# A change to a kernel

A Trainium2 kernel in raw Bass. Each change is traced through the code before it is run; then its result is given, and at the end why.

## The inputs

From the reference program:

~~~python
kernel_name = 'mk_decoder_postln_d1_seqx_r8_43f6bc'
~~~

The reference program's inputs, by name, type and shape:

~~~text
x: float32 [8, 56, 256]
ctx_2048: float32 [8, 1500, 256]
itok_BxS_0_1023: int32 [8, 56]
L0_attn_Wqkv: float32 [768, 256]
L0_attn_Wproj: float32 [256, 256]
L0_xattn_W_kvc: float32 [256, 64]
L0_xattn_W_dq: float32 [256, 96]
L0_xattn_W_uq: float32 [96, 2048]
L0_xattn_W_qr: float32 [96, 1024]
L0_xattn_W_uk: float32 [64, 2048]
L0_xattn_W_kr: float32 [64, 64]
L0_xattn_W_uv: float32 [64, 2048]
L0_xattn_W_o: float32 [2048, 256]
L0_ffn_w1: float32 [1024, 256]
L0_ffn_g1: float32 [256]
L0_ffn_w2: float32 [1024, 256]
L0_ffn_g2: float32 [256]
L0_ffn_w3: float32 [256, 1024]
L0_ffn_g3: float32 [1024]
~~~

## The kernel

This version passes the check below. Parts that the changes do not touch are left out, as marked.

~~~python
from contextlib import ExitStack
import numpy as np
import concourse.bass as bass
from concourse import mybir
ALU = mybir.AluOpType
ACT = mybir.ActivationFunctionType
AXX = mybir.AxisListType.X
F32 = mybir.dt.float32
BF16 = mybir.dt.bfloat16
I32 = mybir.dt.int32
P = 128
B, S, E = 8, 56, 256
N = B * S
EC = E // P
SP = 64
RT, R = 4, 2 * S
NH, HD = 16, 16
HH = NH // 2
NG = RT * 2
VW = 2 * HD + 2
XH, XD, XC, XQ, XR = 16, 128, 64, 96, 64
XP = XH // 2
BH, HN = B // 2, N // 2
QI = 12
LK, LOOKBACK = 1500, 8
WIN = 128
KT, NKT = 125, 12
F = 1024
NEG = -1e30
MAGIC = 12582912.0
LN_EPS, RMS_EPS = 1e-5, 1e-8
C_ID, C_QC, C_QS, C_KC, C_KS, C_IO, C_CB = 0, 128, 184, 240, 368, 496, 624
C_END = C_CB + S
HMASK = C_END
C_ALL = HMASK + HH
# ... lines 36 to 54 left out
def decoder(nc, x, ctx_kv, seg, wqkv, wproj, w_kvc, w_dq, w_uq, w_qr, w_uk, w_kr, w_uv, w_o,
            w1, g1, w2, g2, w3, g3, const, kcos, ksin, kiota, out):
    with ExitStack() as stack:
        def sb(name, shape, dt=F32):
            return stack.enter_context(nc.sbuf_tensor(name, shape, dt))
        def sem(name):
            return stack.enter_context(nc.semaphore(name))
        bank = [stack.enter_context(nc.psum_tensor(f"bank{i}", [P, 512], F32)) for i in range(8)]
# ... lines 63 to 69 left out
        def carve(block, sizes):
            at, pieces = 0, {}
            for name, cols in sizes:
                pieces[name] = block[:, at:at + cols]
                at += cols
            return pieces
        lower = sb("lower", [P, 13696])
        A = carve(lower, [("wqkv_n", 6 * E), ("wproj_n", EC * E), ("xt", EC * B * SP), ("wqkv_t", EC * 3 * E), ("kt", EC * B * SP),
# ... lines 78 to 92 left out
        C = carve(lower, [("wt", 8 * E), ("x1t", EC * N), ("qct", N), ("t2", 4 * N), ("xprob", 3 * 4 * WIN), ("xpt", 2 * 4 * R), ("ctxt", XP * N)])
# ... lines 94 to 156 left out
        wtot = sb("wtot", [P, 3])
        wmean = sb("wmean", [P, 3])
        weps = sb("weps", [P, 3])
        winv = sb("winv", [P, 3])
        wone = sb("wone", [P, 2, 3])
# ... lines 162 to 164 left out
        D = carve(stage, [("junk", F), ("th", F), ("hg", 2 * F), ("hraw", 2 * F),
# ... lines 166 to 182 left out
        s_vp, s_v, s_sc, s_sub, s_exp, s_ptp, s_pt = (sem(n) for n in ("s_vp", "s_v", "s_sc", "s_sub", "s_exp", "s_ptp", "s_pt"))
        s_av, s_attn, s_atp, s_at, s_y, s_res, s_ln = (sem(n) for n in ("s_av", "s_attn", "s_atp", "s_at", "s_y", "s_res", "s_ln"))
        s_var, s_rstd = ([sem(f"{n}{i}") for i in range(3)] for n in ("s_var", "s_rstd"))
        s_up, s_ue = sem("s_up"), sem("s_ue")
        s_wabs, s_winv, s_wtanh, s_wrnd, s_watan, s_wln = (sem(n) for n in ("s_wabs", "s_winv", "s_wtanh", "s_wrnd", "s_watan", "s_wln"))
# ... lines 188 to 217 left out
        def _(sp):
            def load(dst, src, s, **kw):
                sp.dma_start(dst, src, **kw).then_inc(s, 16)
# ... lines 221 to 237 left out
            load(wo_n, w_o.rearrange("(h d) e -> d h e", d=XD), s_wo)
            sp.wait_ge(s_ue, 8)
            load(wn[0][:, :, :], w1.rearrange("(o p) e -> p o e", p=P), s_w[0])
            load(wn[1][:, :, :], w2.rearrange("(o p) e -> p o e", p=P), s_w[1])
            sp.wait_ge(s_ue, 16)
            load(wn[2][:, :, :], w3.rearrange("(o p) e -> p o e", p=P), s_w[2])
            load(g12[:, 0, :], g1.rearrange("(o e) -> o e", o=1).broadcast_to([R, E]), s_g)
# ... lines 245 to 249 left out
            with sp.If(outside > 0):
                sp.wait_ge(s_ue, UNITS)
                sp.wait_ge(s_qf, XP)
                sp.wait_ge(s_krope, 1)
# ... lines 254 to 264 left out
            for s in s_out:
                sp.wait_ge(s, 16 * RT // 2)
        @block.tensor
        def _(pe):
            mm = nc.tensor.matmul
            def turn(dst, src, eye):
                return nc.tensor.transpose(dst, src, eye)
            def turn4(dst, blocks, eye):
                for i, src in enumerate(blocks):
                    n = src.shape[0]
                    last = turn(dst[0:src.shape[1], i * n:(i + 1) * n], src, eye[0:n, 0:n])
                return last
            def turn8(dst, blocks):
                for i, src in enumerate(blocks):
                    last = turn(dst[:, i * P:(i + 1) * P], src, identb[:, :])
                return last
            def unit(u):
                o = bank[unit_bank(u)]
                if u < 2:
                    pe.wait_ge(s_v, 16)
                elif u == 23:
                    pe.wait_ge(s_sub, NG)
                else:
                    pe.wait_ge(s_ue, u - 1)
                if u < 4:
                    if u == 0:
                        pe.wait_ge(s_uq, 16)
                    last = turn4(o, [uq_n[:, (4 * u + i) * XD:(4 * u + i + 1) * XD] for i in range(4)], ident)
                elif u < 8:
                    if u == 4:
                        pe.wait_ge(s_ukuv, 32)
                    last = turn4(o, [ukuv_n[:, (4 * (u - 4) + i) * XD:(4 * (u - 4) + i + 1) * XD] for i in range(4)], ident)
                elif u < 10:
                    if u == 8:
                        pe.wait_ge(s_ue, 8)
                    for i in range(8):
                        h = 8 * (u - 8) + i
# ... lines 302 to 306 left out
                elif u == 11:
                    pe.wait_ge(s_ue, 11)
                    for c in range(EC):
                        last = mm(o[:, c * P:(c + 1) * P], wkvct[:, c * P:(c + 1) * P],
# ... lines 311 to 315 left out
                elif u < 18:
                    if u == 16:
                        pe.wait_ge(s_ue, 16)
                    h = u - 16
                    for c in range(EC):
# ... lines 321 to 364 left out
            def scores(g):
                t, hf = g // 2, g % 2
                o = bank[6 + g % 2]
                if g == 0:
                    pe.wait_ge(s_qk, 4)
                    pe.wait_ge(s_idb, 4)
                if g < 2:
                    pe.wait_ge(s_kblk, g + 1)
                else:
                    pe.wait_ge(s_sub, g - 1)
                mm(o[:, 0:HH * S], identq[:, :], causal[:, :].unsqueeze(1).broadcast_to([SP, HH, S]), start=True, stop=False)
                for a in range(2):
                    last = mm(o[a * SP:(a + 1) * SP, 0:HH * S], qt[:, hf, 2 * t + a, :], kblk[:, t, hf, a, :, :].rearrange("p h s -> p (h s)"), start=False, stop=True)
                last.then_inc(s_sc, 1)
            def prob_turn(g):
                pe.wait_ge(s_exp, g + 1)
                if g >= 2:
                    pe.wait_ge(s_pt, g - 1)
                turn4(bank[g % 2], [prob[:, g % 2, 2 * i:2 * i + 2, :].rearrange("p h s -> p (h s)") for i in range(4)], ident).then_inc(s_ptp, 1)
            def values(g):
                t, hf = g // 2, g % 2
                pe.wait_ge(s_pt, g + 1)
                if g == 0:
                    pe.wait_ge(s_v, 16)
                if hf == 0 and t >= 1:
                    pe.wait_ge(s_attn, t)
                for i in range(4):
                    for a in range(2):
                        last = mm(bank[2][a * SP:(a + 1) * SP, (4 * hf + i) * VW:(4 * hf + i + 1) * VW], probt[:, g % 2, i, a * SP:(a + 1) * SP],
                                  vblk[:, 2 * t + a, 4 * hf + i, :], start=True, stop=True)
                last.then_inc(s_av, 1)
            def attn_turn(t):
                pe.wait_ge(s_attn, t + 1)
                for c in range(EC):
                    last = turn(bank[3][:, c * P:(c + 1) * P], attn[:, t % 2, c * HH:(c + 1) * HH, :].rearrange("p h d -> p (h d)"), ident)
                last.then_inc(s_atp, 1)
            def project(t):
                pe.wait_ge(s_at, t + 1)
                if t >= 1:
                    pe.wait_ge(s_res, t)
                for c in range(EC):
                    last = mm(bank[3][0:R, E:2 * E], attnt[:, c, t * R:(t + 1) * R], wproj_t[:, c, :], start=(c == 0), stop=(c == EC - 1))
                last.then_inc(s_y, 1)
            def latent(f, x_bank, q_bank):
                for t in (2 * f, 2 * f + 1):
                    pe.wait_ge(s_ln, t + 1)
                    for c in range(EC):
                        last = turn(x_bank[:, c * HN + (t - 2 * f) * R:c * HN + (t - 2 * f + 1) * R], x1[:, t, c * P:(c + 1) * P], ident[0:R, 0:R])
                last.then_inc(s_x1tp, 1)
                pe.wait_ge(s_x1t, f + 1)
                pe.wait_ge(s_wdq, 16)
                for c in range(EC):
                    last = mm(q_bank[0:XQ, 0:HN], wdq_n[:, c, :], x1t[:, f, c, :], start=(c == 0), stop=(c == EC - 1))
                last.then_inc(s_qcp, 1)
            def query(i):
                f, pp, kind = i // QI, i % QI // 3, i % 3
                if i % QI == 0:
                    pe.wait_ge(s_qc, f + 1)
                    pe.wait_ge(s_qr, 2)
                if i == QI + 2:
                    pe.wait_ge(s_ue, UNITS)
                back = 2 if i < QI + 2 else 4 if i >= QI + 4 else 0
                if back and i >= 2:
                    pe.wait_ge(s_qi, i - back + 1)
                o = bank[query_bank(i)]
                for j in range(2):
                    if kind == 0:
                        w = wqs[:, 4 * pp + 2 * j:4 * pp + 2 * j + 2, :].rearrange("q h r -> q (h r)")
                    else:
                        w = wqa[:, 4 * pp + 2 * (kind - 1) + j, :]
                    last = mm(o[:, j * HN:(j + 1) * HN], w, qct[:, f * HN:(f + 1) * HN], start=True, stop=True)
                last.then_inc(s_qp, 1)
            scores(0)
            for g in range(NG + 3):
                if g + 1 < NG:
                    scores(g + 1)
                if g < NG:
                    mid = max(SPREAD[g], SPREAD[g + 1] - 1)
                    for u in range(SPREAD[g], mid):
                        unit(u)
                    prob_turn(g)
                    for u in range(mid, SPREAD[g + 1]):
                        unit(u)
                if 0 <= g - 1 < NG:
                    values(g - 1)
                if g >= 4 and g % 2 == 0:
                    project((g - 4) // 2)
                if g >= 3 and g % 2 == 1:
                    attn_turn((g - 3) // 2)
                if g == QSTART:
                    pe.wait_ge(s_ue, 23)
                    latent(0, bank[4], bank[5])
                    unit(23)
                if g >= QSTART:
                    for i in range(QSPREAD[g - QSTART], QSPREAD[g - QSTART + 1]):
                        query(i)
                for h in FFN_HALVES.get(g, ()):
                    unit(24 + h)
            pe.wait_ge(s_pt, NG)
            latent(1, bank[0], bank[1])
            for i in range(QI, 2 * QI):
                query(i)
            def context_out(t, downs):
                pe.wait_ge(s_xo, 2 * t + 2)
                if downs:
                    pe.wait_ge(s_r3, downs)
                if t >= 1:
                    pe.wait_ge(s_xres, t)
                for p in range(XP):
                    last = mm(bank[7][0:R, 0:E], ctxt[:, p, t * R:(t + 1) * R], wvo[:, p, :], start=(p == 0), stop=(p == XP - 1))
                last.then_inc(s_xy, 1)
            def turn_x(t, turned):
# ... lines 477 to 479 left out
                if t == 0:
                    pe.wait_ge(s_ue, UNITS)
                else:
                    pe.wait_ge(s_xqt, t)
# ... lines 484 to 489 left out
            def up(t, hf):
                k = 2 * t + hf
                if hf == 0:
                    pe.wait_ge(s_xqt, t + 1)
                if k >= 1:
                    pe.wait_ge(s_h, k)
                for g in range(2):
                    for c in range(EC):
                        last = mm(bank[1 + 2 * g][0:R, :], xqt[:, t % 2, g, c, :], wt[g][:, c, hf * 512:(hf + 1) * 512], start=(c == 0), stop=(c == EC - 1))
                last.then_inc(s_uv, 1)
            def turn_h(t, turned):
                pe.wait_ge(s_xqt, turned)
                pe.wait_ge(s_hq, t + 1)
                ob = bank[6][:, :].bitcast(BF16)
                for a in range(2):
                    if 2 * t + a >= 1:
                        pe.wait_ge(s_hqt, 2 * t + a)
                    for k in range(4):
                        last = turn(ob[:, (4 + k) * R:(5 + k) * R], hq[:, t % 2, (4 * a + k) * P:(4 * a + k + 1) * P], identb[0:R, 0:R])
                    last.then_inc(s_hqp, 1)
            def down(t, outs):
                pe.wait_ge(s_xres, outs)
                pe.wait_ge(s_hqt, 2 * t + 2)
                if t >= 1:
                    pe.wait_ge(s_r3, t)
                for k in range(8):
                    last = mm(bank[7][0:R, E:2 * E], hqt[:, k, :], wt[2][:, k, :], start=(k == 0), stop=(k == 7))
                last.then_inc(s_y3, 1)
            pe.wait_ge(s_flag, 1)
            outside = pe.value_load(flag[0:1, 0:1])
            with pe.If(outside > 0):
                pe.wait_ge(s_qi, 2 * QI)
                pe.wait_ge(s_ue, UNITS)
                with pe.Fori(0, B) as b:
                    with pe.Fori(0, NKT) as t:
# ... lines 525 to 576 left out
                def xturn(k):
                    pe.wait_ge(s_xnorm, k + 1)
                    if k >= 1:
                        pe.wait_ge(s_xpt, k)
                    for i in range(4):
                        last = turn(bank[0][:, i * R:(i + 1) * R], xprob[:, k % 3, i, :], ident[0:R, 0:R])
                    last.then_inc(s_xptp, 1)
                def xvalues(k):
                    b, hf = k // 2, k % 2
                    pe.wait_ge(s_xpt, k + 1)
                    if hf == 0 and b >= 1:
                        pe.wait_ge(s_xo, b)
                    for a in range(2):
                        last = mm(bank[2][a * XC:(a + 1) * XC, hf * 4 * S:(hf + 1) * 4 * S], vx[:, b, :], xpt[:, k % 2, :, a * S:(a + 1) * S], start=True, stop=True)
                    last.then_inc(s_xop, 1)
# ... lines 592 to 611 left out
        def _(act):
            def copy(dst, src, scale=1.0):
                return nc.scalar.activation(dst, src, ACT.Copy, scale=scale)
            def unit(u):
                o = bank[unit_bank(u)]
                act.wait_ge(s_up, u + 1)
                if u < 4:
                    last = copy(uq_t[:, 4 * u:4 * u + 4, :].rearrange("p h k -> p (h k)"), o[:, 0:4 * XQ])
                elif u < 8:
                    last = copy(ukuv_t[:, 4 * (u - 4):4 * (u - 4) + 4, :].rearrange("p h k -> p (h k)"), o[:, :])
                elif u < 10:
                    last = copy(wqa[:, 8 * (u - 8):8 * (u - 8) + 8, 0:XC], o[0:XQ, :].rearrange("p (h k) -> p h k", h=8))
                elif u == 10:
                    last = copy(wkvct[:, :], o[0:XC, 0:E])
                elif u == 11:
                    ob = o[:, 0:E].rearrange("p (c k) -> p c k", c=EC)
                    copy(wk1[:, :, XC:P], ob[:, :, 0:XR])
                    last = copy(wk2[:, :, XC:P], ob[:, :, XR:2 * XR])
                elif u < 16:
                    last = copy(kv_t[:, :, :, :].rearrange("p c b k -> p (c b k)")[:, 512 * (u - 12):512 * (u - 11)], o[:, :])
                elif u < 18:
                    if u == 16:
                        act.wait_ge(s_qr, 2)
                    h = 4 * (u - 16)
                    copy(ka[:, h:h + 4, :].rearrange("p b k -> p (b k)"), o[:, :])
                    copy(kb[XC:XC + XR // 2, h:h + 4, :].rearrange("p b k -> p (b k)"), o[XC + XR // 2:P, :])
                    last = copy(kb[XC + XR // 2:P, h:h + 4, :].rearrange("p b k -> p (b k)"), o[XC:XC + XR // 2, :])
                elif u == 18:
                    last = copy(vx[:, :, :].rearrange("p b k -> p (b k)"), o[:, :])
                elif u < 23:
                    act.wait_ge(s_flag, 1)
                    last = copy(wvo[:, 2 * (u - 19):2 * (u - 19) + 2, :].rearrange("p h e -> p (h e)"), o[:, :])
                elif u == 23:
                    last = copy(wtot[:, :], o[:, 0:3])
                else:
                    j, h = (u - 24) // 2, (u - 24) % 2
                    ob = o[:, :].bitcast(BF16)
                    if j < 2:
                        last = copy(wt[j][:, :, h * 512:(h + 1) * 512], ob.rearrange("p (c f) -> p c f", c=EC))
                    else:
                        last = copy(wt[2][:, :, h * P:(h + 1) * P], ob.rearrange("p (k e) -> p k e", k=8))
                last.then_inc(s_ue, 1)
            def sum_w(j):
                act.wait_ge(s_w[j], 16)
                if j:
                    act.wait_ge(s_wabs, j)
                nc.scalar.activation(junk_w, wn[j][:, :, :].rearrange("p a b -> p (a b)"), ACT.Abs, accum_out=wsum[:, j:j + 1]).then_inc(s_wabs, 1)
            def tanh_w(v):
                if v == 0:
                    act.wait_ge(s_winv, 1)
                half = wn[v // 2][:, :, :].rearrange("p a b -> p (a b)")[:, v % 2 * F:(v % 2 + 1) * F]
                nc.scalar.activation(half, half, ACT.Tanh, scale=winv[:, v // 2:v // 2 + 1]).then_inc(s_wtanh, 1)
            for k in range(3):
                act.wait_ge(s_wtp, k + 1)
# ... lines 666 to 668 left out
            for m in range(4):
                act.wait_ge(s_qkp, m + 1)
                d = (qt, kt)[m // 2][:, m % 2, :, :].rearrange("p b s -> p (b s)")
                copy(d, bank[(6, 7, 0, 1)[m]][:, :], HD ** -0.5 if m < 2 else 1.0).then_inc(s_qk, 1)
            act.wait_ge(s_zero, 2)
            for t in range(RT):
                act.wait_ge(s_vp, t + 1)
                for a in range(2):
                    src = bank[2 + t][a * SP:a * SP + S, 0:E].rearrange("p (h q d) -> p q h d", h=HH, q=2)
                    for q in range(2):
                        copy(vblk[q * SP:q * SP + S, 2 * t + a, :, q * HD:(q + 1) * HD], src[:, q, :, :]).then_inc(s_v, 1)
            def take_latent(f, x_bank, q_bank):
                act.wait_ge(s_x1tp, f + 1)
                copy(x1t[:, f, :, :].rearrange("p c n -> p (c n)"), x_bank[:, 0:2 * HN]).then_inc(s_x1t, 1)
                act.wait_ge(s_qcp, f + 1)
                copy(qct[:, f * HN:(f + 1) * HN], q_bank[0:XQ, 0:HN]).then_inc(s_qc, 1)
            for g in range(NG):
                act.wait_ge(s_sub, g + 1)
                if g >= 2:
                    act.wait_ge(s_ptp, g - 1)
                nc.scalar.activation(prob[:, g % 2, :, 0:S], srel[:, g % 2, :, :], ACT.Exp).then_inc(s_exp, 1)
                for u in range(SPREAD[g], SPREAD[g + 1]):
                    unit(u)
                if g in (4, 5, 6):
                    sum_w(g - 4)
                if g == min(QSTART, NG - 1):
                    take_latent(0, bank[4], bank[5])
            unit(23)
            tanh_w(0)
            tanh_w(1)
            for v in range(6):
                unit(24 + v)
                if v + 2 < 6:
                    tanh_w(v + 2)
            take_latent(1, bank[0], bank[1])
            act.wait_ge(s_wln, 1)
            nc.scalar.activation(wone[:, 0, :], wone[:, 1, :], ACT.Ln).then_inc(s_watan, 1)
            nc.scalar.activation(segm[:, :], mhalf[0:1, :], ACT.Exp)
            def square_x(t):
                act.wait_ge(s_ln, RT + t + 1)
                if t >= 1:
                    act.wait_ge(s_sq, t)
                nc.scalar.activation(junk[:, 0:E], x2[:, t, :], ACT.Square, accum_out=fs[:, t, 0:1]).then_inc(s_sq, 1)
            def take_x(t):
                act.wait_ge(s_xqp, t + 1)
                if t >= 2:
                    act.wait_ge(s_uv, 2 * (t - 1))
                copy(xqt[:, t % 2, :, :, :].rearrange("p g c s -> p (g c s)"), bank[6][:, :].bitcast(BF16)[:, 0:4 * R]).then_inc(s_xqt, 1)
            def gate(k):
                act.wait_ge(s_uv, k + 1)
                act.wait_ge(s_f, k // 2 + 1)
                if k >= 2:
                    act.wait_ge(s_h, k - 1)
                nc.scalar.activation(th[:, k % 2, :], bank[1][0:R, :], ACT.Tanh, scale=fs[:, k // 2, 14:15]).then_inc(s_th, 1)
            def square_h(k):
                t, hf = k // 2, k % 2
                act.wait_ge(s_h, k + 1)
                if k:
                    act.wait_ge(s_hsq, k)
                nc.scalar.activation(junk[:, 512:1024], hraw[:, t % 2, hf * 512:(hf + 1) * 512], ACT.Square, accum_out=fs[:, t, 16 + hf:17 + hf]).then_inc(s_hsq, 1)
            def take_h(t):
                for a in range(2):
                    act.wait_ge(s_hqp, 2 * t + a + 1)
                    if t >= 1 and a == 0:
                        act.wait_ge(s_y3, t)
                    copy(hqt[:, 4 * a:4 * a + 4, :].rearrange("p k s -> p (k s)"), bank[6][:, :].bitcast(BF16)[:, 4 * R:8 * R]).then_inc(s_hqt, 1)
# ... lines 735 to 789 left out
        def _(v):
            steps = [0]
            def link(ins):
                steps[0] += 1
                ins.then_inc(s_dve, 1)
                v.wait_ge(s_dve, steps[0])
            def turned_prob(g):
                v.wait_ge(s_ptp, g + 1)
                if g >= 2:
                    v.wait_ge(s_av, g - 1)
                nc.vector.tensor_copy(probt[:, g % 2, :, :].rearrange("p h k -> p (h k)"), bank[g % 2][:, :]).then_inc(s_pt, 1)
            def row_stats(n, t, r):
                link(nc.vector.bn_stats(stats[:, :], r))
                link(nc.vector.bn_aggr(mv[:, n, t, :], stats[:, :]))
                nc.vector.tensor_scalar(veps[:, n, t:t + 1], mv[:, n, t, 1:2], LN_EPS, None, ALU.add).then_inc(s_var[n], 1)
            def normal(n, t, r, dst, done):
                v.wait_ge(s_rstd[n], t + 1)
                nc.vector.tensor_scalar(dst, r, mv[:, n, t, 0:1], rstd[:, n, t:t + 1], ALU.subtract, ALU.mult).then_inc(done, 1)
            v.wait_ge(s_zero, 3)
# ... lines 809 to 816 left out
            def soft(g):
                v.wait_ge(s_sc, g + 1)
                s = bank[6 + g % 2][:, 0:HH * S].rearrange("p (h s) -> p h s", h=HH)
                link(nc.vector.tensor_reduce(smax[:, g % 2, :], s, AXX, ALU.max))
                if g >= 2:
                    v.wait_ge(s_exp, g - 1)
                nc.vector.tensor_tensor(srel[:, g % 2, :, :], s, smax[:, g % 2, :].unsqueeze(2).broadcast_to([P, HH, S]), ALU.subtract).then_inc(s_sub, 1)
            def normalise(t):
                v.wait_ge(s_av, 2 * t + 2)
                o = bank[2][:, 0:HH * VW].rearrange("p (h w) -> p h w", h=HH)
                link(nc.vector.reciprocal(orec[:, :, :], o[:, :, 2 * HD:VW]))
                if t >= 2:
                    v.wait_ge(s_atp, t - 1)
                nc.vector.tensor_tensor(attn[:, t % 2, :, :].rearrange("p (h q) d -> p h q d", q=2), o[:, :, 0:2 * HD].rearrange("p h (q d) -> p h q d", q=2),
                                        orec[:, :, :].unsqueeze(3).broadcast_to([P, HH, 2, HD]), ALU.mult).then_inc(s_attn, 1)
            def attn_turned(t):
                v.wait_ge(s_atp, t + 1)
                nc.vector.tensor_copy(attnt[:, :, t * R:(t + 1) * R].rearrange("p c (a s) -> p c a s", a=2),
                                      bank[3][:, 0:E].rearrange("p (c a s) -> p c a s", c=EC, a=2)[:, :, :, 0:S]).then_inc(s_at, 1)
            def add1(t):
                v.wait_ge(s_y, t + 1)
                nc.vector.tensor_tensor(res[:, t % 2, :], bank[3][0:R, E:2 * E], xn[:, t, :], ALU.add).then_inc(s_res, 1)
                v.wait_ge(s_res, t + 1)
                row_stats(0, t, res[:, t % 2, :])
            def norm1(t):
                normal(0, t, res[:, t % 2, :], x1[:, t, :], s_ln)
            qcos = cst[:, C_QC:C_QC + S].unsqueeze(1).unsqueeze(1).broadcast_to([P, 2, BH, S])
            qsin = cst[:, C_QS:C_QS + S].unsqueeze(1).unsqueeze(1).broadcast_to([P, 2, BH, S])
            def query(i):
                f, pp, kind = i // QI, i % QI // 3, i % 3
                v.wait_ge(s_qp, i + 1)
                o = bank[query_bank(i)][:, 0:2 * HN].rearrange("p (j b s) -> p j b s", j=2, b=BH)
                if kind == 0:
                    n = i // 3
                    if n >= 2:
                        v.wait_ge(s_qf, n - 1)
                    for q in range(2):
                        rows = slice(q * XR, (q + 1) * XR)
                        last = nc.vector.tensor_tensor(t2[XR:P, n % 2, :, :, q, :], o[rows, :, :, :], qsin[rows, :, :, :], ALU.mult)
                else:
                    last = nc.vector.tensor_tensor(qf[:, f, 2 * pp + kind - 1, :, :, :].rearrange("p b q s -> p q b s"), o, qcos, ALU.mult)
                last.then_inc(s_qi, 1)
            def round_w(h):
                if h == 0:
                    v.wait_ge(s_krope, 1)
                if h >= 2:
                    v.wait_ge(s_up, 24 + h - 1)
                v.wait_ge(s_wtanh, h + 1)
                nc.vector.tensor_scalar(wrnd[:, h % 2, :], wn[h // 2][:, :, :].rearrange("p a b -> p (a b)")[:, h % 2 * F:(h % 2 + 1) * F],
                                        MAGIC, MAGIC, ALU.add, ALU.subtract).then_inc(s_wrnd, 1)
            soft(0)
            for g in range(NG + 3):
                if g + 1 < NG:
                    soft(g + 1)
                if g < NG:
                    turned_prob(g)
                if g >= 5 and g % 2 == 1:
                    norm1((g - 5) // 2)
                if g >= 3 and g % 2 == 1:
                    normalise((g - 3) // 2)
                if g >= 4 and g % 2 == 0:
                    add1((g - 4) // 2)
                if g >= 3 and g % 2 == 1:
                    attn_turned((g - 3) // 2)
                if g >= QSTART:
                    for i in range(QSPREAD[g - QSTART], QSPREAD[g - QSTART + 1]):
                        query(i)
                if g == 2:
                    v.wait_ge(s_seg, 48)
                    link(nc.vector.tensor_scalar(segc[:, :], segr[:, :], -(WIN - 1) / 2.0, None, ALU.add))
                    link(nc.vector.tensor_tensor(segc[:, :], segc[:, :], segc[:, :], ALU.mult))
                    link(nc.vector.tensor_reduce(segm[:, :], segc[:, :], AXX, ALU.max))
                    nc.vector.tensor_scalar(flag[:, :], segm[:, :], (WIN / 2.0) ** 2 - WIN / 4.0, None, ALU.is_gt).then_inc(s_flag, 1)
                if g == NG - 1:
                    v.wait_ge(s_ue, 24)
                    link(nc.vector.tensor_scalar(wmean[:, :], wtot[:, :], 1.0 / (F * E), None, ALU.mult))
                    link(nc.vector.tensor_scalar(weps[:, :], wmean[:, :], RMS_EPS, None, ALU.add))
                    nc.vector.reciprocal(winv[:, :], weps[:, :]).then_inc(s_winv, 1)
                    link(nc.vector.tensor_scalar(wone[:, 0, :], wmean[:, :], -1.0, 1.0, ALU.mult, ALU.add))
                    link(nc.vector.reciprocal(wone[:, 0, :], wone[:, 0, :]))
                    link(nc.vector.tensor_scalar(wone[:, 1, :], wmean[:, :], 1.0, None, ALU.add))
                    nc.vector.tensor_tensor(wone[:, 1, :], wone[:, 1, :], wone[:, 0, :], ALU.mult).then_inc(s_wln, 1)
                for h in FFN_HALVES.get(g, ()):
                    round_w(h)
            norm1(RT - 1)
            for i in range(QI, 2 * QI):
                query(i)
            def add2(t):
                v.wait_ge(s_xy, t + 1)
                nc.vector.tensor_tensor(res[:, t % 2, :], bank[7][0:R, 0:E], x1[:, t, :], ALU.add).then_inc(s_xres, 1)
                v.wait_ge(s_xres, t + 1)
                row_stats(1, t, res[:, t % 2, :])
            def norm2(t):
                normal(1, t, res[:, t % 2, :], x2[:, t, :], s_ln)
            def scale_x(t):
                f = fs[:, t, :]
                if t == 0:
                    v.wait_ge(s_g, 48)
                v.wait_ge(s_ln, RT + t + 1)
                link(nc.vector.tensor_tensor(xg[:, :, :], x2[:, t, :].unsqueeze(1).broadcast_to([R, 2, E]), g12[:, :, :], ALU.mult))
                nc.vector.tensor_reduce(f[:, 2:4], xg[:, :, :], AXX, ALU.max, apply_absolute_value=True).then_inc(s_xg, 1)
            def quant_x(t):
                f = fs[:, t, :]
# ... lines 920 to 930 left out
                if t >= 2:
                    v.wait_ge(s_xqp, t - 1)
                nc.vector.tensor_scalar(xq[:, t % 2, :, :], xg[:, :, :], MAGIC, None, ALU.subtract).then_inc(s_xq, 1)
                v.wait_ge(s_xq, t + 1)
                link(nc.vector.scalar_tensor_tensor(f[:, 10:12], f[:, 4:6], 1.0 / 127.0, watan[0:R, 0:2], ALU.mult, ALU.mult))
                nc.vector.tensor_scalar(f[:, 14:15], f[:, 10:11], 0.5, None, ALU.mult).then_inc(s_f, 1)
                link(nc.vector.scalar_tensor_tensor(f[:, 15:16], f[:, 10:11], 0.5, f[:, 11:12], ALU.mult, ALU.mult))
            def hidden(k):
                t, hf = k // 2, k % 2
                v.wait_ge(s_th, k + 1)
                if t >= 2:
                    v.wait_ge(s_hg, 2 * (t - 1))
                    v.wait_ge(s_hsq, 2 * (t - 1))
                link(nc.vector.scalar_tensor_tensor(th[:, k % 2, :], th[:, k % 2, :], 1.0, bank[1][0:R, :], ALU.add, ALU.mult))
                nc.vector.tensor_tensor(hraw[:, t % 2, hf * 512:(hf + 1) * 512], th[:, k % 2, :], bank[3][0:R, :], ALU.mult).then_inc(s_h, 1)
            def max_h(t):
                f = fs[:, t, :]
                v.wait_ge(s_hsq, 2 * t + 2)
                link(nc.vector.tensor_tensor(f[:, 19:20], f[:, 16:17], f[:, 17:18], ALU.add))
                link(nc.vector.tensor_tensor(f[:, 20:21], f[:, 15:16], f[:, 15:16], ALU.mult))
                link(nc.vector.scalar_tensor_tensor(f[:, 19:20], f[:, 19:20], 1.0 / F, f[:, 20:21], ALU.mult, ALU.mult))
                nc.vector.tensor_scalar(f[:, 21:22], f[:, 19:20], RMS_EPS, None, ALU.add).then_inc(s_ms, 1)
                v.wait_ge(s_hg, 2 * t + 2)
                link(nc.vector.tensor_reduce(f[:, 18:19], hg[:, t % 2, :], AXX, ALU.max, apply_absolute_value=True))
            def quant_h(t):
                f = fs[:, t, :]
                v.wait_ge(s_rr3, t + 1)
                link(nc.vector.tensor_tensor(f[:, 23:24], f[:, 22:23], f[:, 15:16], ALU.mult))
                link(nc.vector.tensor_scalar(f[:, 24:25], f[:, 18:19], f[:, 23:24], 1e-4, ALU.mult, ALU.max))
                link(nc.vector.reciprocal(f[:, 25:26], f[:, 24:25]))
                link(nc.vector.tensor_scalar(f[:, 26:27], f[:, 25:26], f[:, 23:24], 127.0, ALU.mult, ALU.mult))
                link(nc.vector.scalar_tensor_tensor(f[:, 27:28], f[:, 24:25], 1.0 / 127.0, watan[0:R, 2:3], ALU.mult, ALU.mult))
                link(nc.vector.tensor_scalar(hg[:, t % 2, :], hg[:, t % 2, :], f[:, 26:27], MAGIC, ALU.mult, ALU.add))
                if t >= 2:
                    v.wait_ge(s_hqp, 2 * (t - 1))
                nc.vector.tensor_scalar(hq[:, t % 2, :], hg[:, t % 2, :], MAGIC, None, ALU.subtract).then_inc(s_hq, 1)
            def add3(t):
                v.wait_ge(s_y3, t + 1)
                nc.vector.scalar_tensor_tensor(r3[:, t % 2, :], bank[7][0:R, E:2 * E], fs[:, t, 27:28], x2[:, t, :], ALU.mult, ALU.add).then_inc(s_r3, 1)
                v.wait_ge(s_r3, t + 1)
                row_stats(2, t, r3[:, t % 2, :])
            def norm3(t):
                if t >= 2:
                    v.wait_ge(s_out[t % 2], 16 * (t // 2))
                normal(2, t, r3[:, t % 2, :], yout[:, t % 2, :], s_yo)
# ... lines 976 to 1037 left out
            with v.Else():
                def xmaxima(k):
                    v.wait_ge(s_xs, k + 1)
                    if k >= 3:
                        v.wait_ge(s_xexp, k - 2)
                    nc.vector.tensor_reduce(xmax[:, k % 3, :], bank[4 + k % 2][0:R, :].rearrange("p (h k) -> p h k", h=4), AXX, ALU.max, negate=True).then_inc(s_xmax, 1)
                def xrecip(k):
                    v.wait_ge(s_xexp, k + 1)
                    if k >= 3:
                        v.wait_ge(s_xnorm, k - 2)
                    nc.vector.reciprocal(xrec[:, k % 3, :], xsum[:, k % 3, :]).then_inc(s_xrec, 1)
                def xturned(k):
                    v.wait_ge(s_xptp, k + 1)
                    if k >= 2:
                        v.wait_ge(s_xop, k - 1)
                    nc.vector.tensor_copy(xpt[:, k % 2, :, :].rearrange("p h k -> p (h k)"), bank[0][:, 0:4 * R]).then_inc(s_xpt, 1)
# ... lines 1054 to 1080 left out
        def _(g):
# ... lines 1082 to 1106 left out
                            segf[0:S, :].unsqueeze(2).broadcast_to([S, B, WIN]), ALU.subtract).then_inc(s_pool, 1)
            g.wait_ge(s_pool, 5)
            g.tensor_tensor(dist[:, :, :], dist[:, :, :], dist[:, :, :], ALU.mult).then_inc(s_pool, 1)
            g.wait_ge(s_pool, 6)
            g.tensor_scalar(xmask[:, :, :], dist[:, :, :], LOOKBACK ** 2 / 4.0, NEG, ALU.is_gt, ALU.mult).then_inc(s_mask, 1)
            def root(n, t):
                g.wait_ge(s_var[n], t + 1)
                g.tensor_tensor(rstd[:, n, t:t + 1], veps[:, n, t:t + 1], mhalf[:, :], ALU.pow).then_inc(s_rstd[n], 1)
            root(0, 0)
            root(0, 1)
            g.wait_ge(s_rstd[0], 2)
            g.wait_ge(s_ue, 18)
            kc = cst[XC:P, C_KC:C_KC + WIN].unsqueeze(1).broadcast_to([XR, B, WIN])
            ks = cst[XC:P, C_KS:C_KS + WIN].unsqueeze(1).broadcast_to([XR, B, WIN])
            g.tensor_tensor(ka[XC:P, :, :], ka[XC:P, :, :], kc, ALU.mult).then_inc(s_pool, 1)
            g.tensor_tensor(kb[XC:P, :, :], kb[XC:P, :, :], ks, ALU.mult).then_inc(s_pool, 1)
            g.wait_ge(s_pool, 8)
            g.tensor_tensor(ka[XC:P, :, :], ka[XC:P, :, :], kb[XC:P, :, :], ALU.add).then_inc(s_krope, 1)
            g.wait_ge(s_krope, 1)
            root(0, 2)
            g.wait_ge(s_rstd[0], RT - 1)
            for n in range(2 * QI // 3):
                if n == QI // 3:
                    g.wait_ge(s_qf, n)
                    root(0, 3)
                    g.wait_ge(s_rstd[0], RT)
                g.wait_ge(s_qi, 3 * n + 3)
                rope = qf[XR:P, n // 4, 2 * (n % 4):2 * (n % 4) + 2, :, :, :].rearrange("p h b q s -> p (h b q s)")
                g.tensor_tensor(rope, rope, t2[XR:P, n % 2, :, :, :, :].rearrange("p h b q s -> p (h b q s)"), ALU.add).then_inc(s_qf, 1)
            g.wait_ge(s_qf, XP)
            def rms_x(t):
                f = fs[:, t, :]
                g.wait_ge(s_sq, t + 1)
                g.tensor_scalar(f[:, 12:13], f[:, 0:1], 1.0 / E, RMS_EPS, ALU.mult, ALU.add).then_inc(s_pool, 1)
                g.wait_ge(s_pool, 9 + t)
                g.tensor_tensor(f[:, 1:2], f[:, 12:13], mhalf[:, :], ALU.pow).then_inc(s_rr, 1)
            def gain_h(k):
                t, cols = k // 2, slice((k % 2) * 512, (k % 2 + 1) * 512)
                g.wait_ge(s_h, k + 1)
                if t == 0:
                    g.wait_ge(s_g, 48)
                if t >= 2:
                    g.wait_ge(s_hq, t - 1)
                g.tensor_tensor(hg[:, t % 2, cols], hraw[:, t % 2, cols], g3b[:, cols], ALU.mult).then_inc(s_hg, 1)
            def root_h(t):
                g.wait_ge(s_ms, t + 1)
                g.tensor_tensor(fs[:, t, 22:23], fs[:, t, 21:22], mhalf[:, :], ALU.pow).then_inc(s_rr3, 1)
# ... lines 1154 to 1177 left out
                        gain_h(2 * t + 1)
                    for t in tile(k, DVE_MH):
                        root_h(t)
KS = 2 * B
PE_OUT, DVE_ADD2, DVE_NORM2, ACT_SQX, DVE_QX = 7, 8, 9, 9, 10
PE_TURN_X, ACT_XT, PE_UP0, ACT_GATE0, DVE_H0 = 11, 11, 12, 12, 13
PE_UP1, ACT_GATE1, DVE_H1, ACT_SQH, DVE_MH = 14, 14, 15, 15, 16
DVE_QH, PE_TURN_H, ACT_TAKE_H, PE_DOWN, DVE_ADD3, DVE_NORM3 = 17, 17, 17, 18, 18, 19
STEPS = DVE_NORM3 + 4 * (RT - 1) + 1
FFN_HALVES = {8: (0, 1), 9: (2, 3), 10: (4, 5)}
QSTART = 7
QSPREAD = [0, 4, 8, 12, 12]
def unit_bank(u):
    return 4 + u % 2 if u < 23 else 6 + u % 2
def query_bank(i):
    return 4 + i % 2 if i < QI else 4 + i % 4
def tile(k, first):
    t, off = divmod(k - first, 4)
    return [t] if off == 0 and 0 <= t < RT else []
def started(k, first):
    return min(RT, max(0, (k - 1 - first) // 4 + 1))
UNITS = 30
SPREAD = [0, 4, 8, 12, 16, 18, 20, 23, 23]
def kernel(x, ctx_2048, itok_BxS_0_1023, L0_attn_Wqkv, L0_attn_Wproj, L0_xattn_W_kvc, L0_xattn_W_dq, L0_xattn_W_uq,
# ... lines 1202 to 1215 left out
    for name, a in named.items():
        a = np.ascontiguousarray(a)
        arrays[f"in_{name}"] = a
        args.append(nc.dram_tensor(f"in_{name}", a.shape, mybir.dt.from_np(a.dtype), kind="ExternalInput").ap())
    args.append(nc.dram_tensor("out_y", (N, E), F32, kind="ExternalOutput").ap())
# ... lines 1221 to 1224 left out
~~~

## The check

Each version is built for the chip and then run in the instruction-level simulator with its race detector on. The run must end, and the outputs must be finite and agree with the reference within bounds. A version can fail by a data race, a semaphore race, a deadlock, NaN or inf, wrong values, a read of memory that it has not written, or a refusal by the build. The simulator fills memory that was never written with NaN and refuses most reads of bytes that still belong to an earlier tile.

## Change 1, to the kernel above

~~~diff
--- before.py
+++ after.py
@@ -284,7 +284,9 @@
                     pe.wait_ge(s_v, 16)
                 elif u == 23:
                     pe.wait_ge(s_sub, NG)
-                else:
+                elif u == 24:
+                    pe.wait_ge(s_res, RT)
+                elif u != 25:
                     pe.wait_ge(s_ue, u - 1)
                 if u < 4:
                     if u == 0:
@@ -422,7 +424,7 @@
                     pe.wait_ge(s_qc, f + 1)
                     pe.wait_ge(s_qr, 2)
                 if i == QI + 2:
-                    pe.wait_ge(s_ue, UNITS)
+                    pe.wait_ge(s_ue, 24)
                 back = 2 if i < QI + 2 else 4 if i >= QI + 4 else 0
                 if back and i >= 2:
                     pe.wait_ge(s_qi, i - back + 1)
@@ -435,35 +437,36 @@
                     last = mm(o[:, j * HN:(j + 1) * HN], w, qct[:, f * HN:(f + 1) * HN], start=True, stop=True)
                 last.then_inc(s_qp, 1)
             scores(0)
-            for g in range(NG + 3):
+            for g in range(NG):
                 if g + 1 < NG:
                     scores(g + 1)
-                if g < NG:
-                    mid = max(SPREAD[g], SPREAD[g + 1] - 1)
-                    for u in range(SPREAD[g], mid):
-                        unit(u)
-                    prob_turn(g)
-                    for u in range(mid, SPREAD[g + 1]):
-                        unit(u)
-                if 0 <= g - 1 < NG:
+                mid = max(SPREAD[g], SPREAD[g + 1] - 1)
+                for u in range(SPREAD[g], mid):
+                    unit(u)
+                prob_turn(g)
+                for u in range(mid, SPREAD[g + 1]):
+                    unit(u)
+                if g >= 1:
                     values(g - 1)
                 if g >= 4 and g % 2 == 0:
                     project((g - 4) // 2)
                 if g >= 3 and g % 2 == 1:
                     attn_turn((g - 3) // 2)
-                if g == QSTART:
-                    pe.wait_ge(s_ue, 23)
-                    latent(0, bank[4], bank[5])
-                    unit(23)
-                if g >= QSTART:
-                    for i in range(QSPREAD[g - QSTART], QSPREAD[g - QSTART + 1]):
-                        query(i)
-                for h in FFN_HALVES.get(g, ()):
+            unit(23)
+            values(NG - 1)
+            pe.wait_ge(s_ue, 23)
+            latent(0, bank[4], bank[5])
+            project(RT - 2)
+            for i in range(2 * QI):
+                query(i)
+                if i == 1:
+                    attn_turn(RT - 1)
+                if i == 3:
+                    project(RT - 1)
+                if i == QI - 1:
+                    latent(1, bank[0], bank[1])
+                for h in FFN_HALVES.get(i, ()):
                     unit(24 + h)
-            pe.wait_ge(s_pt, NG)
-            latent(1, bank[0], bank[1])
-            for i in range(QI, 2 * QI):
-                query(i)
             def context_out(t, downs):
                 pe.wait_ge(s_xo, 2 * t + 2)
                 if downs:
@@ -691,16 +694,15 @@
                     unit(u)
                 if g in (4, 5, 6):
                     sum_w(g - 4)
-                if g == min(QSTART, NG - 1):
-                    take_latent(0, bank[4], bank[5])
             unit(23)
-            tanh_w(0)
-            tanh_w(1)
+            take_latent(0, bank[4], bank[5])
             for v in range(6):
-                unit(24 + v)
-                if v + 2 < 6:
-                    tanh_w(v + 2)
-            take_latent(1, bank[0], bank[1])
+                tanh_w(v)
+            for i in range(2 * QI):
+                if i == QI - 1:
+                    take_latent(1, bank[0], bank[1])
+                for h in FFN_HALVES.get(i, ()):
+                    unit(24 + h)
             act.wait_ge(s_wln, 1)
             nc.scalar.activation(wone[:, 0, :], wone[:, 1, :], ACT.Ln).then_inc(s_watan, 1)
             nc.scalar.activation(segm[:, :], mhalf[0:1, :], ACT.Exp)
@@ -865,11 +867,10 @@
                 nc.vector.tensor_scalar(wrnd[:, h % 2, :], wn[h // 2][:, :, :].rearrange("p a b -> p (a b)")[:, h % 2 * F:(h % 2 + 1) * F],
                                         MAGIC, MAGIC, ALU.add, ALU.subtract).then_inc(s_wrnd, 1)
             soft(0)
-            for g in range(NG + 3):
+            for g in range(NG):
                 if g + 1 < NG:
                     soft(g + 1)
-                if g < NG:
-                    turned_prob(g)
+                turned_prob(g)
                 if g >= 5 and g % 2 == 1:
                     norm1((g - 5) // 2)
                 if g >= 3 and g % 2 == 1:
@@ -878,29 +879,35 @@
                     add1((g - 4) // 2)
                 if g >= 3 and g % 2 == 1:
                     attn_turned((g - 3) // 2)
-                if g >= QSTART:
-                    for i in range(QSPREAD[g - QSTART], QSPREAD[g - QSTART + 1]):
-                        query(i)
                 if g == 2:
                     v.wait_ge(s_seg, 48)
                     link(nc.vector.tensor_scalar(segc[:, :], segr[:, :], -(WIN - 1) / 2.0, None, ALU.add))
                     link(nc.vector.tensor_tensor(segc[:, :], segc[:, :], segc[:, :], ALU.mult))
                     link(nc.vector.tensor_reduce(segm[:, :], segc[:, :], AXX, ALU.max))
                     nc.vector.tensor_scalar(flag[:, :], segm[:, :], (WIN / 2.0) ** 2 - WIN / 4.0, None, ALU.is_gt).then_inc(s_flag, 1)
-                if g == NG - 1:
-                    v.wait_ge(s_ue, 24)
-                    link(nc.vector.tensor_scalar(wmean[:, :], wtot[:, :], 1.0 / (F * E), None, ALU.mult))
-                    link(nc.vector.tensor_scalar(weps[:, :], wmean[:, :], RMS_EPS, None, ALU.add))
-                    nc.vector.reciprocal(winv[:, :], weps[:, :]).then_inc(s_winv, 1)
-                    link(nc.vector.tensor_scalar(wone[:, 0, :], wmean[:, :], -1.0, 1.0, ALU.mult, ALU.add))
-                    link(nc.vector.reciprocal(wone[:, 0, :], wone[:, 0, :]))
-                    link(nc.vector.tensor_scalar(wone[:, 1, :], wmean[:, :], 1.0, None, ALU.add))
-                    nc.vector.tensor_tensor(wone[:, 1, :], wone[:, 1, :], wone[:, 0, :], ALU.mult).then_inc(s_wln, 1)
-                for h in FFN_HALVES.get(g, ()):
+            v.wait_ge(s_ue, 24)
+            link(nc.vector.tensor_scalar(wmean[:, :], wtot[:, :], 1.0 / (F * E), None, ALU.mult))
+            link(nc.vector.tensor_scalar(weps[:, :], wmean[:, :], RMS_EPS, None, ALU.add))
+            nc.vector.reciprocal(winv[:, :], weps[:, :]).then_inc(s_winv, 1)
+            link(nc.vector.tensor_scalar(wone[:, 0, :], wmean[:, :], -1.0, 1.0, ALU.mult, ALU.add))
+            link(nc.vector.reciprocal(wone[:, 0, :], wone[:, 0, :]))
+            link(nc.vector.tensor_scalar(wone[:, 1, :], wmean[:, :], 1.0, None, ALU.add))
+            nc.vector.tensor_tensor(wone[:, 1, :], wone[:, 1, :], wone[:, 0, :], ALU.mult).then_inc(s_wln, 1)
+            normalise(RT - 1)
+            for i in range(2 * QI):
+                query(i)
+                if i == 0:
+                    add1(RT - 2)
+                if i == 1:
+                    attn_turned(RT - 1)
+                if i == 2:
+                    norm1(RT - 2)
+                if i == 3:
+                    add1(RT - 1)
+                if i == 6:
+                    norm1(RT - 1)
+                for h in FFN_HALVES.get(i + 1, ()):
                     round_w(h)
-            norm1(RT - 1)
-            for i in range(QI, 2 * QI):
-                query(i)
             def add2(t):
                 v.wait_ge(s_xy, t + 1)
                 nc.vector.tensor_tensor(res[:, t % 2, :], bank[7][0:R, 0:E], x1[:, t, :], ALU.add).then_inc(s_xres, 1)
@@ -1113,8 +1120,7 @@
                 g.wait_ge(s_var[n], t + 1)
                 g.tensor_tensor(rstd[:, n, t:t + 1], veps[:, n, t:t + 1], mhalf[:, :], ALU.pow).then_inc(s_rstd[n], 1)
             root(0, 0)
-            root(0, 1)
-            g.wait_ge(s_rstd[0], 2)
+            g.wait_ge(s_rstd[0], 1)
             g.wait_ge(s_ue, 18)
             kc = cst[XC:P, C_KC:C_KC + WIN].unsqueeze(1).broadcast_to([XR, B, WIN])
             ks = cst[XC:P, C_KS:C_KS + WIN].unsqueeze(1).broadcast_to([XR, B, WIN])
@@ -1123,10 +1129,11 @@
             g.wait_ge(s_pool, 8)
             g.tensor_tensor(ka[XC:P, :, :], ka[XC:P, :, :], kb[XC:P, :, :], ALU.add).then_inc(s_krope, 1)
             g.wait_ge(s_krope, 1)
+            root(0, 1)
             root(0, 2)
             g.wait_ge(s_rstd[0], RT - 1)
             for n in range(2 * QI // 3):
-                if n == QI // 3:
+                if n == 1:
                     g.wait_ge(s_qf, n)
                     root(0, 3)
                     g.wait_ge(s_rstd[0], RT)
@@ -1184,11 +1191,9 @@
 PE_UP1, ACT_GATE1, DVE_H1, ACT_SQH, DVE_MH = 14, 14, 15, 15, 16
 DVE_QH, PE_TURN_H, ACT_TAKE_H, PE_DOWN, DVE_ADD3, DVE_NORM3 = 17, 17, 17, 18, 18, 19
 STEPS = DVE_NORM3 + 4 * (RT - 1) + 1
-FFN_HALVES = {8: (0, 1), 9: (2, 3), 10: (4, 5)}
-QSTART = 7
-QSPREAD = [0, 4, 8, 12, 12]
+FFN_HALVES = {6: (0,), 8: (1,), 10: (2,), 13: (3,), 15: (4,), 17: (5,)}
 def unit_bank(u):
-    return 4 + u % 2 if u < 23 else 6 + u % 2
+    return 4 + u % 2 if u < 23 else 6 if u == 23 else 2 + u % 2
 def query_bank(i):
     return 4 + i % 2 if i < QI else 4 + i % 4
 def tile(k, first):
~~~

### Trace

1. Hunks in order.
- PE `unit`: u 24 waits `s_res` 4, u 25 waits nothing, u 26-29 keep `s_ue` u-1.
- PE `query`: the wait at i = 14 falls from `s_ue` 30 to 24.
- PE main loop: ends at g = 7. Then come `unit(23)`, `values(7)`, `latent(0)` on banks 4/5, `project(2)`, and 24 queries with `attn_turn(3)` after i = 1, `project(3)` after i = 3, `latent(1)` after i = 11, and units 24-29 spread. `pe.wait_ge(s_pt, NG)` is removed.
- ACT: `take_latent(0)` after `unit(23)`, six `tanh_w` in a row, then units and `take_latent(1)` in the PE's order.
- DVE: loop ends at g = 7, then the `wtot` chain, `normalise(3)`, and queries with `add1(2)`, `attn_turned(3)`, `norm1(2)`, `add1(3)`, `norm1(3)` and `round_w` between.
- Pool: `root(0, 1)` moves behind `s_krope`, and `root(0, 3)` moves to n = 1.
- Constants: a new `FFN_HALVES`; `unit_bank` gives 6 for u 23 and banks 2/3 for u 24-29.

2. Unit banks. u = 24 to 29 go to 2, 3, 2, 3, 2, 3. Bank 2 was last read by `normalise(3)`, bank 3 by `add1(3)`. `s_res` reaches 4 only at `add1(3)`, behind `normalise(3)` on the DVE, so unit 24's wait covers both banks and unit 25 inherits it on the PE. Unit 26 waits `s_ue` 25, meaning unit 24 has been copied; unit 29 waits 28, meaning unit 27 has. Reuse is ordered.

3. Unit 23 is now in bank 6. `pe.wait_ge(s_sub, NG)` says that `soft(7)` and everything before it has read banks 6 and 7. Query 14 is the first query in bank 6 and waits `s_ue` 24, so `copy(wtot...)` is done. Query 15 takes bank 7, free since the `s_sub` wait. Query 16 has back = 4 and waits `s_qi` 13, so query 12 has left bank 4. Closed.

4. The removed `s_pt` wait. `latent(1, bank[0], bank[1])` overwrites the probability banks. `values(7)` on the PE still does `pe.wait_ge(s_pt, g + 1)` with 8, earlier in the stream. That line replaces the removed one.

5. Could the new order deadlock? PE `unit(23)` needs `s_sub` 8, produced at DVE g = 6. DVE at g = 7 needs `s_ptp` 8 and `s_atp` 3, both before `unit(23)` on the PE. The DVE then waits `s_ue` 24; ACT reaches `unit(23)` after exp 7, which needs `s_sub` 8 and `s_ptp` 6.
`normalise(3)` needs `s_av` 8 from `values(7)`, itself needing only `s_pt` 8. `latent(0)` needs `s_ln` 2: `norm1(1)` at g = 7 needs `s_rstd[0]` 2, and `root(0, 1)` stands behind `s_ue` 18, which units 16 and 17 at g = 4 supply. No cycle so far.

6. Pool against DVE, middle trips. `root(0, 2)` needs `s_var[0]` 3 from `add1(2)` after query 0; nothing the DVE does up to there needs `s_qf`. Pool n = 0 needs `s_qi` 3, giving `s_qf` 1. At n = 1, `root(0, 3)` needs `s_var[0]` 4 from `add1(3)` after query 3. DVE query 6 needs `s_qf` 1, query 9 needs `s_qf` 2, and `norm1(3)` after query 6 needs `s_rstd[0]` 4. All precede their waits.

7. `round_w`. h = 0 to 5 run after DVE queries 5, 7, 9, 12, 14, 16; units 24-29 run after PE queries 6, 8, 10, 13, 15, 17. `round_w(2)` waits `s_up` 25, unit 24 after PE query 6; `round_w(5)` waits 28, unit 27 after query 13. ACT takes units 24, 25, 26, then `take_latent(1)` at i = 11, then 27-29, which is the PE's order. `tanh_w` needs only `s_winv` 1, and `wn` is not reloaded in the printed lines. Settled.

8. Later use of bank 2. `xvalues(0)` writes it, and the PE's early wait for `s_ue` 30 at query 14 is gone. The body of `xscores` is left out. `xvalues` waits `s_xpt`, which follows `s_xptp` and `s_xnorm`; the semaphore names suggest an exp behind them, but its issuing lines are not printed. This stays unproved. Bank 3 in `up` is safer: `turn_x(0)` still does `pe.wait_ge(s_ue, UNITS)`.

9. Bank 3 with the moved attention tail. Is every PE write in bank 3 ordered with every DVE read there? The writers are `attn_turn(t)` in columns 0:256 on 128 partitions and `project(t)` in columns 256:512 on 112 partitions. The readers are `attn_turned(t)` and `add1(t)`.
`project(2)` waits `s_at` 3, so it follows `attn_turned(2)`. `project(3)` waits `s_at` 4 and `s_res` 3. Both hold.

10. `attn_turn(3)` against `add1(2)`. Before the change, the DVE ran `add1(2)` at g = 8 and `normalise(3)` at g = 9. The wait `pe.wait_ge(s_attn, t + 1)`, value 4, therefore also said that `add1(2)` had left bank 3. The same held for t = 1 and 2: `add1(t - 1)` at g = 2t + 2, `normalise(t)` at g = 2t + 3.
After the change the DVE text is `normalise(RT - 1)`, then `query(0)`, then `add1(RT - 2)`. `s_attn` is 4 before `add1(2)` is issued.

11. Is there another wait on the PE between `project(2)` and `attn_turn(3)`? The stream is `project(2)` (inc `s_y` to 3), `query(0)` (waits `s_qc` 1, `s_qr` 2), `query(1)` (`back and i >= 2` is false, so no wait), then `attn_turn(3)` with `s_attn` 4. None names `s_res` 3, `s_y`'s reader, or `s_qi`. The first wait that would is `project(3)`'s `s_res` 3, after `attn_turn(3)`.
On the other side, `add1(2)` waits only `s_y` 3, and `attn_turned(3)`, which waits `s_atp` 4, is later. So `bank[3][0:R, E:2 * E]` may be read while two transposes write `bank[3][:, 0:256]`.

12. Do disjoint columns save it? The Trainium skill's PSUM page says that TensorE writing and VectorE reading one bank × 32-partition quadrant at the same time raises a collision, at a different address too, and asks for guarding by bank. Partitions 0 to 111 are shared, so all four quadrants meet. The kernel guards disjoint halves of bank 7 this way: `context_out` in columns 0:E waits `s_r3`, and `down` in columns E:2E waits `s_xres`.

13. Other reuse around the tail. `add1(3)` writes `res[:, 1]` after `norm1(1)` at g = 7. `normalise(3)` writes `attn[:, 1]` after `s_atp` 2. `add1(2)` writes `res[:, 0]` long after `norm1(0)`. The layout of `lower` is partly left out; the printed part shows `x1t`, `qct` and `t2` written later than before relative to attention.

14. Weighing. No deadlock or uninitialised read appears, and values would be right where the two accesses miss each other. The fault met first is the unordered pair on bank 3, `attn_turn(3)` against `add1(2)`, left open because `normalise(3)` moved ahead of `add1(2)`. Bank 2 at `xvalues(0)` is a weaker second. The forecast is a PSUM bank conflict reported as a race. The remaining chance is that the detector compares only overlapping columns.

Verdict before the run: it fails with a data race (chance of passing: 13 in 100).

### Result

The version failed with a data race.

~~~text
PsumBankConflict: PSUM bank conflict (core 0): DVE READ(bank3) and the earlier PE WRITE(bank3) both use PSUM bank 3, partitions 0-31, and nothing orders them: the earlier instruction is PE instruction #289 and engine DVE is only synchronized with PE instructions through #285.
Prior Instruction I-519 :  PE Matmult out=[dt.float32@bank3_set+128:[[512, 128], [1, 128]]] in=[dt.float32@cst_set:[[688, 128], [1, 128]], dt.float32@lower_set+12672:[[13696, 128], [1, 128]]] start_tensor_calc=True stop_tensor_calc=True is_transpose=True tile_size=(128, 128) tile_position=(0, 0)  update:S[s_atp]++1
Current Instruction I-2054 : DVE TensorTensor wait:S[s_y]>=3 out=[dt.float32@res_set:[[512, 112], [1, 256]]] in=[dt.float32@bank3_set+256:[[512, 112], [1, 256]], dt.float32@xn_set+512:[[1024, 112], [1, 256]]] op=AluOpType.add  update:S[s_res]++1
~~~

## Trying a fix

Steps 10 to 12 found it. The earlier PE write I-519, instruction #289 with `s_atp`, is a transpose of `attn_turn(3)`; the DVE read I-2054, waiting `s_y` 3, is `add1(2)`. DVE synchronisation with PE reaches only #285. The transposes need `s_res` 3 first.

~~~diff
--- before.py
+++ after.py
@@ -461,4 +461,5 @@
                 query(i)
                 if i == 1:
+                    pe.wait_ge(s_res, RT - 1)
                     attn_turn(RT - 1)
                 if i == 3:
~~~

The third `s_res` increment follows `add1(2)`'s read of bank 3. Its inputs, `project(2)` and query 0, precede the new wait, so no cycle arises; the fourth increment needs `project(3)`, issued after it, so the count is safe. Earlier turns keep `add1(t - 1)` before `normalise(t)`. The remaining risk is a hidden second fault: bank 2 at `xvalues(0)`, or buffers sharing storage in left-out lines. Chance of passing: 84 in 100.

The patched version passed the check.

The run confirms that the one new wait closes the pair; it was not run on a chip. The patch cures the fault: bank 3 is now guarded by completion of `add1(2)`. It gives up the overlap of that add with the two transposes and with the PE's `query(2)` behind them, which had waited only `s_qi` 1, and keeps the rest of the change. Putting `add1(RT - 2)` ahead of `normalise(RT - 1)` on the DVE is another place, not run here.

## Why change 1 failed

Two engines that touch one PSUM bank in the same 32-partition quadrant need an order, whatever their columns; the Trainium skill's PSUM page asks for a guard by bank × quadrant. Before the change no wait named this pair: the DVE's text order gave it, since `add1(2)` at g = 8 came before `normalise(3)` at g = 9. On a chip, accesses that overlapped in time would raise `PSUM_COLLISION` and could return wrong reads.

The trace in hindsight. Steps 10 to 12 decided it, and they hold on the pair itself.

Step 11 is false in "The first wait that would is `project(3)`'s `s_res` 3". `query(2)` first waits `s_qi` 1 and `query(3)` waits `s_qi` 2, and the DVE gives that second count in `query(1)`, after `add1(2)`. Both waits follow `attn_turn(3)`, so the finding stands.

The result settles step 14's doubt: the detector objects although the columns differ. Step 8 rested on left-out lines. The patched version keeps that bank 2 order and passes the simulator.

To carry over. When a consumer's instructions are reordered, check every semaphore wait that had also covered an earlier instruction of that engine. For PSUM, test the freed pair by bank and quadrant, even where the columns are disjoint.
